# A change to a kernel

A Trainium2 kernel in Tile. Each change is traced through the code before it is run; then its result is given, and at the end why.

## The inputs

From the reference program:

~~~python
kernel_name = 'mk_decoder_postln_d1_seqx_r4_25ef60'
~~~

The reference program's inputs, by name, type and shape:

~~~text
x: float32 [32, 256, 256]
ctx_1024: float32 [32, 256, 256]
L0_attn_W_in: float32 [1024, 256]
L0_attn_b_in: float32 [1024]
L0_attn_conv_w: float32 [512, 1, 3]
L0_attn_conv_b: float32 [512]
L0_attn_W_x: float32 [96, 512]
L0_attn_W_dt: float32 [512, 64]
L0_attn_b_dt: float32 [512]
L0_attn_A_log: float32 [512, 16]
L0_attn_W_out: float32 [256, 512]
L0_attn_b_out: float32 [256]
L0_xattn_w_q: float32 [256, 256]
L0_xattn_b_q: float32 [256]
L0_xattn_w_k: float32 [256, 256]
L0_xattn_b_k: float32 [256]
L0_xattn_w_v: float32 [256, 256]
L0_xattn_b_v: float32 [256]
L0_xattn_w_o: float32 [256, 256]
L0_xattn_b_o: float32 [256]
L0_ffn_w1: float32 [8, 256, 704]
L0_ffn_w3: float32 [8, 256, 704]
L0_ffn_w2: float32 [8, 704, 256]
~~~

## The kernel

This version passes the check below. Parts that the changes do not touch are left out, as marked.

~~~python
from contextlib import ExitStack
import concourse.bass as bass
import concourse.tile as tile
from concourse import mybir
from concourse.masks import make_identity
from concourse._compat import with_exitstack
F32 = mybir.dt.float32
AF = mybir.ActivationFunctionType
ALU = mybir.AluOpType
AX = mybir.AxisListType
PSUM = bass.MemoryType.PSUM
DRAM = bass.MemoryType.DRAM
P = 128
B, L, D = 32, 256, 256
DI, NS, DTR = 512, 16, 64
NDC = DI // P
CHUNK = 64
NL = 8
DL = 16
NQ = NS // NL
GB = 2
STRIP = DL * GB
NBLK = DI // STRIP
NJ = P // STRIP
STEPS = B * NBLK
AHEAD = 3
HBUFS = 6
RING = 6
H, DK = 16, 16
NG = 4
XP = DTR + 1 + 2 * NS
E, FF = 8, 704
NFC = 6
CT = L // E
LANDING = 4.5
PATIENCE = 15.0
MARGIN = 0.5
EPS = 1e-5
class Clock:
    def __init__(self):
        self.at = {"PE": 0.0, "ACT": 0.0, "DVE": 0.0, "POOL": 0.0, "SP": 0.0}
        self.base = 0.0
        self.now = 0.0
    def spend(self, engine, us, after=0.0):
        self.at[engine] = max(self.at[engine], after, self.base) + us
        return self.at[engine] + 0.3
class Chain:
    def __init__(self, gen, lag):
        self.gen, self.lag, self.over = gen, lag, False
        self.ready, self.engine = 0.0, "SP"
    def time(self):
        t = self.ready() if callable(self.ready) else self.ready
        return t if t is None or self.engine != "DVE" else t + MARGIN
    def step(self, clock, base):
        clock.base = base
        try:
            self.ready, self.engine = next(self.gen)
        except StopIteration:
            self.over = True
def in_order(clock, chains):
    while True:
        live = [(c, c.time()) for c in chains if not c.over]
        if not live:
            return
        able = [(max(t, clock.at[c.engine]), t + c.lag, n, c) for n, (c, t) in enumerate(live)
                if t is not None]
        assert able, "no chain can go on"
        first = min(able)
        rivals = [x for x in able if x[3].engine == first[3].engine and x[0] <= first[0] + 0.15]
        start, _, _, c = min(rivals, key=lambda x: x[1:3])
        clock.now = max(clock.now, start)
        c.step(clock, start)
@with_exitstack
def decoder_kernel(ctx: ExitStack, tc: tile.TileContext, a: dict, out: bass.AP):
    nc = tc.nc
    clock = Clock()
    spend = clock.spend
    cpool = ctx.enter_context(tc.tile_pool(name="const", bufs=1))
    dram = ctx.enter_context(tc.tile_pool(name="dram", bufs=1, space=DRAM))
    ident = cpool.tile([P, P], F32, name="ident")
    make_identity(nc, ident)
    power = cpool.tile([P, 2, 1], F32, name="power")
    nc.gpsimd.memset(power, -0.5)
    x2d = dram.tile([B, L, D], F32, name="x2d")
    ph = ctx
    ph.enter_context(tc.manual_schedule())
    wp = ph.enter_context(tc.tile_pool(name="w", bufs=1))
    keep = ph.enter_context(tc.tile_pool(name="keep", bufs=1))
    unit1 = ph.enter_context(tc.tile_pool(name="unit1", bufs=1))
    unit2 = ph.enter_context(tc.tile_pool(name="unit2", bufs=2))
    unit3 = ph.enter_context(tc.tile_pool(name="unit3", bufs=3))
    esp = ph.enter_context(tc.tile_pool(name="esp", bufs=4))
    ldp = ph.enter_context(tc.tile_pool(name="ldp", bufs=AHEAD + 1))
    hp = ph.enter_context(tc.tile_pool(name="hp", bufs=HBUFS))
    small = ph.enter_context(tc.tile_pool(name="small", bufs=4))
    bcd = ph.enter_context(tc.tile_pool(name="bcd", bufs=2, space=DRAM))
    ps_bu = ph.enter_context(tc.tile_pool(name="ps_bu", bufs=1, space=PSUM))
    ps_mm = ph.enter_context(tc.tile_pool(name="ps_mm", bufs=RING, space=PSUM))
    xs, x1s, cts = {}, {}, {}
    def load_x(b):
        xs[b] = unit2.tile([P, 2, D], F32, tag="x", name=f"x_{b}")
        nc.sync.dma_start(xs[b], a["x"][b].rearrange("(t p) d -> p t d", p=P))
        xs_at[b] = clock.now + LANDING
    def load_x1(b):
        x1s[b] = unit2.tile([P, 2, D], F32, tag="x1", name=f"x1_{b}")
        nc.sync.dma_start(x1s[b], a["x"][b].rearrange("(t p) d -> p t d", p=P))
    def load_ctx(b):
        cts[b] = unit1.tile([P, 2, L], F32, tag="ctxT", name=f"ctxT_{b}")
        nc.sync.dma_start(cts[b], a["ctxT"][b].rearrange("(k p) t -> p k t", p=P))
    def weight(name, rows, cols):
        t = wp.tile([P, rows // P, cols], F32, name=name)
        nc.sync.dma_start(t, a[name].rearrange("(k p) c -> p k c", p=P))
        return t
    def column(name, cols):
        t = wp.tile([P, cols], F32, name=name)
        nc.sync.dma_start(t, a[name])
        return t
    def row(name):
        t = wp.tile([P, D], F32, name=name)
        nc.sync.dma_start(t, a[name].partition_broadcast(P))
        return t
    w_in = weight("w_in", D, 2 * DI)
    b_in = column("b_in", 2 * NDC)
    conv_w = column("conv_w", NDC * 3)
    conv_b = column("conv_b", NDC)
    w_x = wp.tile([P, NDC, XP], F32, name="w_x")
    nc.gpsimd.memset(w_x[:, :, DTR : DTR + 1], 0.0)
    src = a["w_x"].rearrange("(k p) c -> p k c", p=P)
    nc.sync.dma_start(w_x[:, :, :DTR], src[:, :, :DTR])
    nc.sync.dma_start(w_x[:, :, DTR + 1 :], src[:, :, DTR:])
    w_dt = wp.tile([DTR + 1, DI], F32, name="w_dt")
    nc.sync.dma_start(w_dt[:DTR], a["w_dt"])
    for c in range(NDC):
        src = a["b_dt"][:, c : c + 1].rearrange("p o -> o p")
        nc.sync.dma_start(w_dt[DTR:, c * P : (c + 1) * P], src)
    one = wp.tile([P, 1], F32, name="one")
    nc.gpsimd.memset(one, 0.0)
    nc.gpsimd.memset(one[DTR : DTR + 1], 1.0)
    a_neg = wp.tile([P, NJ, GB, NDC * NQ], F32, name="a_neg")
    src = a["a_log"].rearrange("(j r g) (k n) -> j g k r n", r=DL, g=GB, n=NL)
# ... lines 141 to 145 left out
    nc.scalar.activation(a_neg, a_neg, AF.Exp)
    nc.vector.tensor_scalar_mul(a_neg, a_neg, -1.0)
    b_out = row("b_out")
    w_k = weight("w_k", D, NG * P)
    b_k = column("b_k", NG)
    w_v = weight("w_v", D, D)
    w_out = weight("w_out", DI, D)
    w_q = weight("w_q", D, NG * P)
    b_q = column("b_q", NG)
    w_o = weight("w_o", D, D)
    b_o = row("b_o")
    b_v = wp.tile([P, 2, 1], F32, name="b_v")
    nc.sync.dma_start(b_v, a["b_v"].rearrange("(k p o) -> p k o", p=P, o=1))
    xpad = keep.tile([P, NDC, L + 2], F32, name="xpad")
    for i in range(2):
        nc.vector.tensor_scalar_mul(xpad[:, :, i], b_in[:, :NDC], -1.0)
    for k in range(3):
        t = small.tile([P, NDC], F32, tag="ln_st", name="tap_b")
# ... lines 164 to 166 left out
    taps = keep.tile([P, NDC * 3, P], F32, name="taps")
# ... lines 168 to 170 left out
    for i in range(3):
        t = keep.tile([P, GB, NQ, L], F32, name=f"da_{i}")
        nc.gpsimd.memset(t, 0.0)
        das.append(t)
    sel_y = keep.tile([P, GB, STRIP], F32, name="sel_y")
    nc.gpsimd.memset(sel_y, 0.0)
    for g in range(GB):
        at = sel_y[:, g].rearrange("p (r g) -> p g r", g=GB)[:, g]
        nc.gpsimd.memset(at, 1.0)
        for base, sign in ((0, 1), (NL - 1, -1)):
# ... lines 181 to 189 left out
    sel_b = keep.tile([XP - NS, NQ, P], F32, name="sel_b")
# ... lines 191 to 196 left out
        base=-DTR - 1,
# ... lines 198 to 200 left out
    v = keep.tile([P, 2, H, 32], F32, name="v")
    nc.gpsimd.memset(v, 0.0)
    nc.gpsimd.memset(v[:, :, :, DK : DK + 1], 1.0)
    mpad = keep.tile([P, 2, NG, P], F32, name="mpad")
    nc.gpsimd.memset(mpad, 0.0)
    asking = []
    free = [0.0] * RING
    def take(n, rank, t):
        asking.append(rank)
        def when():
            if len(free) < n or min(asking) < rank:
                return None
            return max(t, sorted(free)[n - 1])
        yield when, "PE"
        asking.remove(rank)
        free.sort()
        del free[:n]
    def done(n, t):
        free.extend(n * [t])
    def bank(name):
        return ps_mm.tile([P, 2 * L], F32, tag="mm", name=name)
    bv = unit1.tile([P, 2, P], F32, tag="xT", name="bv")
    nc.vector.tensor_copy(bv, b_v.to_broadcast([P, 2, P]))
    ps = bank("ps_bv")
    for k in range(2):
        nc.tensor.matmul(ps[:, :D], bv[:, k, :], w_o[:, k, :], start=(k == 0), stop=(k == 1))
    nc.vector.tensor_tensor(b_o, ps[:, :D], b_o, ALU.add)
    MM = 0.43
    EV = {1: 0.47, 2: 0.6, 4: 1.06}
    VE = {1: 0.41, 2: 0.69}
    GP = {1: 0.7, 2: 1.27, 4: 2.36}
    def layernorm(tiles, t):
        n = len(tiles)
        mv = small.tile([P, n, 2], F32, tag="ln_mv", name="ln_mv")
        for i, x in enumerate(tiles):
            st = small.tile([P, 6], F32, tag="ln_st", name="ln_st")
# ... lines 237 to 239 left out
        rstd = small.tile([P, n, 1], F32, tag="ln_rstd", name="ln_rstd")
        nc.gpsimd.tensor_scalar_add(rstd, mv[:, :, 1:2], EPS)
        nc.gpsimd.tensor_tensor(rstd, rstd, power[:, :n, :], ALU.pow)
        off = small.tile([P, n, 1], F32, tag="ln_off", name="ln_off")
# ... lines 244 to 250 left out
        return spend("ACT", 0.6 * n)
    def transposes(src):
        ps = bank("ps_tr").rearrange("p (k t n) -> p k t n", k=2, t=2)
        for k in range(2):
            for t in range(2):
                nc.tensor.transpose(ps[:, k, t, :], src[:, t, k * P : (k + 1) * P], ident)
        return ps.rearrange("p k t n -> p k (t n)"), spend("PE", 0.6)
    def product(name, lefts, rights):
        ps = bank(name).rearrange("p (j n) -> p j n", j=2)
        for j in range(2):
            terms = list(zip(lefts(j), rights(j)))
            for k, (l, r) in enumerate(terms):
                nc.tensor.matmul(ps[:, j, :], l, r, start=(k == 0), stop=(k == len(terms) - 1))
        return ps, spend("PE", 2 * len(terms) * MM)
    def biased(dst, f, bias, ps, c2, first=0):
        for c in (2 * c2, 2 * c2 + 1):
            nc.scalar.activation(
                dst[:, c], ps[:, c % 2], f, bias=bias[:, first + c : first + c + 1]
            )
        return spend("ACT", 2 * EV[1])
    xs_at, xps, dds, sress, bcds, ygs, spread, silus = {}, {}, {}, {}, {}, {}, {}, []
    gated, stored = {}, []
    def exps():
        nc.scalar.preload_act_table_set("natural_log_exp_and_others")
        spend("ACT", 1.28)
    def pre(b):
        yield from take(1, 3, xs_at[b])
        ps, t = transposes(xs.pop(b))
        yield t, "ACT"
        xT = unit1.tile([P, 2, L], F32, tag="xT", name=f"xT_{b}")
# ... lines 281 to 283 left out
        def project(m2):
            return product(
                "ps_in",
                lambda j: [w_in[:, k, (2 * m2 + j) * P : (2 * m2 + j + 1) * P] for k in range(2)],
                lambda j: [xT[:, k, :] for k in range(2)],
            )
# ... lines 290 to 298 left out
        for m2, (ps, t) in enumerate(pss):
# ... lines 300 to 305 left out
        sres = unit3.tile([P, NDC, L], F32, tag="sres", name=f"sres_{b}")
# ... lines 307 to 314 left out
        for c2 in range(2):
# ... lines 316 to 320 left out
            pss.append(ps)
            yield t - 0.3, "PE" if c2 == 0 else "ACT"
        spend("ACT", 1.28)
        u = unit1.tile([P, NDC, L], F32, tag="u", name=f"u_{b}")
        for c2 in range(2):
            t = biased(u, AF.Silu, conv_b, pss[c2], c2)
            done(1, t)
        nc.scalar.activation(sres, sres, AF.Silu)
        spend("ACT", EV[4])
        sress[b] = sres
# ... lines 331 to 333 left out
        yield from take(1, 3, t)
        ps = bank("ps_x")[:, :L]
        for k in range(NDC):
            nc.tensor.matmul(
# ... lines 338 to 340 left out
        xp = unit2.tile([P, L], F32, tag="xp", name=f"xp_{b}")
# ... lines 342 to 344 left out
        xps[b] = xp
        bcds[b] = bcd.tile([NS, L], F32, tag="bcd", name=f"bcd_{b}")
# ... lines 347 to 359 left out
        z = unit1.tile([P, NDC, L], F32, tag="delta", name=f"delta_{b}")
        e = unit1.tile([P, NDC, L], F32, tag="e", name=f"ez_{b}")
        for c2, (ps, t) in enumerate(pss):
# ... lines 363 to 367 left out
        nc.scalar.activation(e, e, AF.Exp, scale=-1.0)
        yield spend("ACT", EV[4]), "POOL"
        for h in range(2):
            cc = slice(2 * h, 2 * h + 2)
            lost = unit1.tile([P, 2, L], F32, tag="xT", name=f"lost_{b}")
            nc.gpsimd.tensor_scalar(lost, e[:, cc], 1.0, -1.0, op0=ALU.add, op1=ALU.add)
            nc.gpsimd.tensor_tensor(lost, e[:, cc], lost, ALU.subtract)
            nc.gpsimd.tensor_tensor(z[:, cc], z[:, cc], lost, ALU.add)
            yield spend("POOL", 3 * GP[2]), "POOL" if h == 0 else "ACT"
        nc.scalar.activation(e, e, AF.Ln, bias=1.0)
        yield spend("ACT", EV[4]), "POOL"
        nc.gpsimd.tensor_tensor(z, z, e, ALU.add)
# ... lines 380 to 382 left out
        dds[b] = bcd.tile([2, DI, L], F32, tag="dd", name=f"dd_{b}")
# ... lines 384 to 388 left out
        nc.sync.dma_start(dds[b][1].rearrange("(c p) t -> p c t", p=P), u)
        spread[b] = t + 3.0
    def pres():
        for b in range(B):
            yield from pre(b)
        while silus:
            silus.pop(0)()
    loads, lds_at, c_bcs, b_bcs, das_of, bus, hs = {}, {}, {}, {}, {}, {}, {}
    decayed, recurred, summable = {}, {}, {}
    h_free = [0.0] * HBUFS
    def load_step(i):
        b, k = divmod(i, NBLK)
        t = ldp.tile([P, 2, GB, L], F32, tag="ld", name=f"ld_{b}_{k}")
        for s in range(2):
            src = dds[b][s, k * STRIP : (k + 1) * STRIP].rearrange("(r g) t -> r (g t)", g=GB)
            nc.sync.dma_start(
                t[:, s].rearrange("p g t -> p (g t)"),
                src.unsqueeze(1).to_broadcast([DL, NL, GB * L]),
            )
        loads[i] = t
        lds_at[i] = clock.now + LANDING
    def load_c(b):
        t = unit2.tile([P, NQ, L], F32, tag="c_bc", name=f"c_bc_{b}")
        for q in range(NQ):
            src = bcds[b][q * NL : (q + 1) * NL]
            nc.sync.dma_start(t[:, q], src.unsqueeze(0).to_broadcast([DL, NL, L]))
        c_bcs[b] = t
    def spread_b(b):
        t = ps_bu.tile([P, NQ, L], F32, tag="b_bc", name=f"b_bc_{b}")
        xp = xps.pop(b)
        for q in range(NQ):
            nc.tensor.matmul(t[:, q, :], sel_b[:, q, :], xp[: XP - NS], start=True, stop=True)
        b_bcs[b] = t, spend("PE", NQ * MM)
# ... lines 422 to 440 left out
    def scan():
# ... lines 442 to 445 left out
        for i in range(STEPS):
# ... lines 447 to 450 left out
            yield max(lds_at[i], b_bcs[b][1], recurred.get(i - 1, 0.0) - 0.3 - MARGIN), "DVE"
            b_bc = b_bcs[b][0]
            for g in range(GB):
                if g:
                    yield t - 0.3 - MARGIN, "DVE"
                bu = ps_bu.tile([P, NQ, L], F32, tag="bu", name="bu")
                nc.vector.tensor_tensor(
                    bu, loads[i][:, 1, g].unsqueeze(1).to_broadcast([P, NQ, L]), b_bc, ALU.mult
                )
                t = spend("DVE", 0.66)
                if g == GB - 1:
                    del loads[i]
                    if k == NBLK - 1 and b + 1 < B:
                        yield t, "PE"
                        spread_b(b + 1)
                t -= 0.3 + MARGIN
                if g == 0:
                    yield lambda: (
                        max(t, decayed[i], min(h_free)) if i in decayed and h_free else None
                    ), "DVE"
                    h_free.sort()
                    del h_free[0]
                    h = hs[i] = hp.tile([P, GB, NQ, L], F32, tag="h", name="h")
                else:
                    yield t, "DVE"
                nc.vector.tensor_tensor_scan(
                    h[:, g].rearrange("p q t -> p (q t)"),
                    das_of[i][:, g].rearrange("p q t -> p (q t)"),
                    bu.rearrange("p q t -> p (q t)"),
                    0.0,
                    op0=ALU.mult,
                    op1=ALU.add,
                )
                t = spend("DVE", 1.17)
            del das_of[i]
            recurred[i] = t
    def weighted():
        for i in range(STEPS):
            yield lambda: recurred.get(i), "POOL"
            c_bc = c_bcs[i // NBLK].unsqueeze(1).to_broadcast([P, GB, NQ, L])
            nc.gpsimd.tensor_tensor(hs[i], hs[i], c_bc, ALU.mult)
            summable[i] = spend("POOL", GP[4])
    def sums():
        for i in range(NJ - 1, STEPS, NJ):
# ... lines 495 to 510 left out
            t = spend("PE", GB * NQ * MM + 0.3)
            h_free.extend(NJ * [t])
            for j in range(NJ):
                del hs[i - j]
            yield t, "DVE"
            if c == 0:
                ygs[b] = unit2.tile([P, NDC, L], F32, tag="yg", name=f"yg_{b}")
# ... lines 518 to 520 left out
            if c == NDC - 1:
                gated[b] = t
    kts, x1Ts, attended, oSs, ending = {}, {}, [], [], []
    def keys():
        for b in range(B):
            load_ctx(b)
            t0 = clock.now + LANDING
            yield lambda: max(t0, attended[-1] if b else 0.0) if len(attended) >= b else None, "PE"
            ctxT = cts.pop(b)
            kT = unit1.tile([P, NG, L], F32, tag="kT", name=f"kT_{b}")
            for g2 in range(2):
                yield from take(1, 4, t0)
                ps, t = product(
                    "ps_qk",
                    lambda j: [
                        w_k[:, k, (2 * g2 + j) * P : (2 * g2 + j + 1) * P] for k in range(2)
                    ],
                    lambda j: [ctxT[:, k, :] for k in range(2)],
                )
                yield t, "ACT"
                t = biased(kT, AF.Identity, b_k, ps, g2)
                done(1, t)
            yield from take(1, 4, t0)
            ps, t = product(
                "ps_v",
                lambda t: [ctxT[:, k, t * P : (t + 1) * P] for k in range(2)],
                lambda t: [w_v[:, k, :] for k in range(2)],
            )
            yield t, "ACT"
            nc.scalar.copy(v[:, :, :, :DK], ps.rearrange("p t (h d) -> p t h d", d=DK))
            t = spend("ACT", EV[2])
            done(1, t)
            kts[b] = kT, t
    def mixes():
        for b in range(B):
            if b >= 2:
                yield lambda: stored[b - 2] + 3.0 if len(stored) >= b - 1 else None, "SP"
            load_x1(b)
            yield clock.now + LANDING, "POOL"
            x1 = x1s[b]
            nc.gpsimd.tensor_tensor(
                x1, x1, b_out.unsqueeze(1).to_broadcast([P, 2, D]), ALU.add
            )
            spend("POOL", GP[2])
            yield lambda: gated.get(b), "PE"
            yield from take(1, 2, gated[b])
            yg = ygs.pop(b)
            ps, t = product(
                "ps_out",
                lambda t: [yg[:, k, t * P : (t + 1) * P] for k in range(NDC)],
                lambda t: [w_out[:, k, :] for k in range(NDC)],
            )
            yield t, "DVE"
            nc.vector.tensor_tensor(x1, ps, x1, ALU.add)
            t = spend("DVE", VE[2])
            done(1, t)
            t = yield from layernorm([x1[:, t, :] for t in range(2)], t)
            yield lambda: None if x1Ts else t, "PE"
            yield from take(1, 2, t)
            ps, t = transposes(x1)
            yield t, "ACT"
            x1T = unit1.tile([P, 2, L], F32, tag="x1T", name=f"x1T_{b}")
            nc.scalar.copy(x1T, ps)
            t = spend("ACT", EV[2])
            done(1, t)
            x1Ts[b] = x1T, t
            yield t, "POOL"
            nc.gpsimd.tensor_tensor(x1, x1, b_o.unsqueeze(1).to_broadcast([P, 2, D]), ALU.add)
            spend("POOL", GP[2])
    def attn(b):
        yield lambda: x1Ts[b][1] if b in x1Ts else None, "PE"
        x1, (x1T, tx) = x1s.pop(b), x1Ts[b]
        qT = unit1.tile([P, NG, L], F32, tag="qT", name=f"qT_{b}")
        for g2 in range(2):
            yield from take(1, 2, tx)
            ps, t = product(
                "ps_qk",
                lambda j: [w_q[:, k, (2 * g2 + j) * P : (2 * g2 + j + 1) * P] for k in range(2)],
                lambda j: [x1T[:, k, :] for k in range(2)],
            )
            yield t, "ACT"
            tq = biased(qT, AF.Identity, b_q, ps, g2)
            done(1, tq)
        del x1Ts[b]
        yield lambda: max(tq, kts[b][1]) if b in kts else None, "PE"
        kT = kts.pop(b)[0]
        def scores(g, left, right):
            ss = [bank("s").rearrange("p (t n) -> p t n", t=2) for _ in range(4)]
            for t in range(2):
                for j in range(4):
                    r = 32 * j
                    nc.tensor.matmul(
                        ss[j][:, t, :],
                        left[r : r + 32, g, t * P : (t + 1) * P],
                        right[r : r + 32, g, :],
                        start=True,
                        stop=True,
                    )
            return ss, spend("PE", 2 * MM + 0.5)
        t = tq
        for g in range(NG):
            yield from take(4, 2, tq)
            ss, ts = scores(g, qT, kT)
            for j, s in enumerate(ss):
                yield ts, "DVE"
                nc.vector.tensor_reduce(mpad[:, :, g, 32 * j + DK], s, AX.X, ALU.max)
                t = spend("DVE", VE[2])
                done(1, t)
        for g2 in range(2):
            yield from take(1, 2, t)
            ps = bank("ps_m").rearrange("p (j t n) -> p j t n", j=2, t=2)
            for j in range(2):
                for n in range(2):
                    nc.tensor.transpose(ps[:, j, n, :], mpad[:, n, 2 * g2 + j, :], ident)
            yield spend("PE", 0.6), "DVE"
            q2 = qT[:, 2 * g2 : 2 * g2 + 2, :]
            nc.vector.tensor_tensor(q2, q2, ps.rearrange("p j t n -> p j (t n)"), ALU.subtract)
            tq = spend("DVE", VE[2])
            done(1, tq)
        def attend(g, ess):
            oT = bank("ps_oT")[:, :L]
            for k in range(2):
                for j in range(4):
                    nc.tensor.matmul(
                        oT[32 * j : 32 * j + 32, :],
                        v[:, k, 4 * g + j, :],
                        ess[j][:, k, :],
                        start=(k == 0),
                        stop=(k == 1),
                        tile_position=(0, 32 * j),
                        skip_group_check=True,
                    )
            return oT, spend("PE", 2 * MM + 0.3)
        last, oS, te = None, None, 0.0
        for g in range(NG + 1):
            if g < NG:
                yield from take(4, 2, tq)
                ss, ts = scores(g, kT, qT)
            if g:
                yield from take(1, 0, te)
                oT, to = attend(g - 1, last)
            if g < NG:
                ess = []
                for s in ss:
                    yield ts, "ACT"
                    es = esp.tile([P, 2, L], F32, tag="es", name="es")
                    nc.scalar.activation(es, s, AF.Exp, scale=1.0 / DK**0.5)
                    ess.append(es)
                    te = spend("ACT", EV[2])
                    done(1, te)
                last = ess
            else:
                attended.append(to)
            if g:
                if g % 2:
                    yield lambda: None if oSs else to, "ACT"
                    oS = unit1.tile([P, 2, L], F32, tag="oT", name="oS")
# ... lines 678 to 685 left out
    def finishes():
        for b in range(B):
            yield from finish(b)
    def finish(b):
        att = unit1.tile([P, 2, H, DK], F32, tag="att", name=f"att_{b}")
        HH = H // 2
        for g2 in range(2):
# ... lines 693 to 702 left out
            rec = small.tile([P, 2, HH, 1], F32, tag="rec", name="rec")
# ... lines 704 to 714 left out
        ps, t = transposes(att.rearrange("p t h d -> p t (h d)"))
        yield t, "ACT"
        aT = unit1.tile([P, 2, L], F32, tag="aT", name=f"aT_{b}")
# ... lines 718 to 721 left out
        ps, t = product(
            "ps_o",
            lambda t: [aT[:, k, t * P : (t + 1) * P] for k in range(2)],
            lambda t: [w_o[:, k, :] for k in range(2)],
        )
# ... lines 727 to 734 left out
    def attns():
        for b in range(B):
            yield from attn(b)
    REST = FF - (NFC - 1) * P
    FOUR = P // CT
    LATE = 2
    UNITS = [
# ... lines 742 to 747 left out
    class Buffers:
        def __init__(self, own):
            self.own, self.units = own, []
            self.free = {"w13": [0.0, 0.0], "w2": [0.0] if own else 3 * [0.0]}
        def w13(self):
            if self.own:
                t = unit2.tile([P, 2, FF], F32, tag="w13", name="w13")
                return [t[:, k] for k in range(2)]
            return [ldp.tile([P, FF], F32, tag="ld", name="w13y") for _ in range(2)]
        def w2(self):
            if self.own:
                t = unit1.tile([P, NFC, D], F32, tag="w2", name="w2")
                return [t[:, :3], t[:, 3:]]
            return [hp.tile([P, 3, D], F32, tag="h", name="w2y") for _ in range(2)]
        def h(self, u, n):
            m = 2 * L // n
            if self.own:
                t = unit1.tile([P, 3 * m, n], F32, tag="h_ff", name=f"h_{u}")
                return [t[:, b * m : b * m + m, :] for b in range(3)]
            return [
                unit1.tile([P, m, n], F32, tag=tag, name=f"h_{tag}_{u}")
                for tag in ("u", "delta", "e")
            ]
        def x(self, u):
            pool, tag = (unit2, "xe") if self.own else (unit3, "sres")
            return pool.tile([P, 2, D], F32, tag=tag, name=f"xe_{u}")
        def xT(self, u):
            tag = "x2T" if self.own else "xT"
            return unit1.tile([P, 2, 2, P], F32, tag=tag, name=f"x2T_{u}")
    def fetches(bufs, kind):
        n = 0
        yield lambda: 0.0 if bufs.own or len(gated) == B else None, "SP"
        while todo or n < len(bufs.units):
            if n == len(bufs.units):
                bufs.units.append(todo.pop(0))
            u = bufs.units[n]
            n += 1
            for which in ("w1", "w3") if kind == "w13" else ("w2",):
                for e in sorted(set(UNITS[u][1])):
                    yield lambda: min(bufs.free[kind]) if bufs.free[kind] else None, "SP"
                    bufs.free[kind].remove(min(bufs.free[kind]))
                    if kind == "w13":
                        t = bufs.w13()
                        for k in range(2):
                            nc.sync.dma_start(t[k], a[which][e, k * P : (k + 1) * P])
                    else:
                        t = bufs.w2()
                        src = a["w2"][e, : 3 * P].rearrange("(k p) d -> p k d", p=P)
                        nc.sync.dma_start(t[0], src)
                        src = a["w2"][e, 3 * P : 5 * P].rearrange("(k p) d -> p k d", p=P)
                        nc.sync.dma_start(t[1][:, :2, :], src)
                        nc.sync.dma_start(t[1][:REST, 2, :], a["w2"][e, 5 * P :])
                    w_tiles[u, which, e] = t
                    w_at[u, which, e] = clock.now + 2 * LANDING
    def rows_of(t, u, j):
        (b, e) = UNITS[u][0][j], UNITS[u][1][j]
        return t[b : b + FOUR, CT * e : CT * (e + 1), :]
    def load_xe(bufs, u):
        xes[u] = bufs.x(u)
        for j in range(2):
            nc.sync.dma_start(xes[u][:, j, :], rows_of(x2d, u, j))
        x_at[u] = clock.now + LANDING
    def input_of(u):
        last = UNITS[u][0][1] + FOUR - 1
        return stored[last] + 3.0 if len(stored) > last else None
    def expert_unit(bufs, u, follower):
# ... lines 814 to 818 left out
        FS = [(e, f) for e in ee for f in range(NFC - 1)] + [(e, NFC - 1) for e in ee]
# ... lines 820 to 824 left out
        ps = bank("ps_xe").rearrange("p (k e n) -> p k e n", k=2, e=2)
# ... lines 826 to 831 left out
        tx = spend("ACT", EV[2])
# ... lines 833 to 848 left out
        def weights(which, b):
            need = [(u, which, FS[m_in * b + i][0]) for i in range(m_in)]
            return lambda: max(w_at[x] for x in need) if all(x in w_at for x in need) else None
        def parts(b):
            if m_in * b + m_in <= len(FS) - len(ee):
                return [(P, 0, m_in)]
            return [(P, 0, m_in - len(ee)), (REST, m_in - len(ee), m_in)]
# ... lines 856 to 871 left out
        def silu():
            for b in range(3):
                for m, i, j in parts(b):
                    nc.scalar.activation(h[b][:m, i:j, :], h[b][:m, i:j, :], AF.Silu)
            th.append(spend("ACT", 2.4))
# ... lines 877 to 931 left out
    def units(bufs):
        n = 0
        while todo or n < len(bufs.units):
            yield lambda: 0.0 if n < len(bufs.units) or not todo else None, "SP"
            if n < len(bufs.units):
                u = bufs.units[n]
                n += 1
                follower = lambda: bufs.units[n] if n < len(bufs.units) else None
                yield from expert_unit(bufs, u, follower)
    load_x(0)
    xs_at[0] = LANDING
    chains = [
# ... lines 944 to 949 left out
        Chain(finishes(), -3.0),
        Chain(pres(), 1.0),
        Chain(keys(), 1.5),
    ]
    for own in (True, False):
        bufs = Buffers(own)
        chains += [Chain(fetches(bufs, "w13"), 0.0), Chain(fetches(bufs, "w2"), 0.0)]
        chains += [Chain(units(bufs), 3.0)]
    in_order(clock, chains)
def _laid_out(i):
    import numpy as np
    def heads(w):
        p = np.zeros((H, 32) + w.shape[1:], w.dtype)
        p[:, :DK] = w.reshape((H, DK) + w.shape[1:])
        return p
    def columns(v):
        v = v.reshape(-1, P, int(np.prod(v.shape[1:], dtype=int)))
        return v.transpose(1, 0, 2).reshape(P, -1)
    b_k = heads(i["L0_xattn_b_k"])
    b_k[:, DK] = 1.0
    return {
        "x": i["x"],
        "ctxT": i["ctx_1024"].transpose(0, 2, 1),
        "w_in": i["L0_attn_W_in"].T,
        "b_in": columns(i["L0_attn_b_in"]),
        "conv_w": columns(i["L0_attn_conv_w"]),
        "conv_b": columns(i["L0_attn_conv_b"]),
        "w_x": i["L0_attn_W_x"].T,
        "w_dt": i["L0_attn_W_dt"].T,
        "b_dt": columns(i["L0_attn_b_dt"]),
        "a_log": columns(i["L0_attn_A_log"]),
        "w_out": i["L0_attn_W_out"].T,
        "b_out": i["L0_attn_b_out"],
        "w_q": heads(i["L0_xattn_w_q"]).reshape(NG * P, D).T,
        "b_q": columns(heads(i["L0_xattn_b_q"]).reshape(-1)),
        "w_k": heads(i["L0_xattn_w_k"]).reshape(NG * P, D).T,
        "b_k": columns(b_k.reshape(-1)),
        "w_v": i["L0_xattn_w_v"].T,
        "b_v": i["L0_xattn_b_v"],
        "w_o": i["L0_xattn_w_o"].T,
        "b_o": i["L0_xattn_b_o"],
        "w1": i["L0_ffn_w1"],
        "w3": i["L0_ffn_w3"],
        "w2": i["L0_ffn_w2"],
    }
def kernel(**inputs):
# ... lines 996 to 1000 left out
    for name, v in _laid_out({k: np.asarray(v) for k, v in inputs.items()}).items():
        v = np.ascontiguousarray(v)
        arrays[f"in_{name}"] = v
        aps[name] = nc.dram_tensor(
            f"in_{name}", v.shape, mybir.dt.from_np(v.dtype), kind="ExternalInput"
        ).ap()
    out = nc.dram_tensor("out", (B, L, D), F32, kind="ExternalOutput").ap()
# ... lines 1008 to 1012 left out
~~~

## The check

Each version is built for the chip and then run in the instruction-level simulator with its race detector on. The run must end, and the outputs must be finite and agree with the reference within bounds. A version can fail by a data race, a semaphore race, a deadlock, NaN or inf, wrong values, a read of memory that it has not written, or a refusal by the build. The simulator fills memory that was never written with NaN and refuses most reads of bytes that still belong to an earlier tile. Tile gives a tile its slot at its first write; tiles of one tag take their slots in the order in which the code first writes them, while other ready work may be reordered; a deadlock over slots is found when the kernel is built.

## Change 1, to the kernel above

~~~diff
--- before.py
+++ after.py
@@ -25,7 +25,7 @@
 STEPS = B * NBLK
 AHEAD = 3
 HBUFS = 6
-RING = 6
+RING = 5
 H, DK = 16, 16
 NG = 4
 XP = DTR + 1 + 2 * NS
@@ -119,6 +119,19 @@
         t = wp.tile([P, D], F32, name=name)
         nc.sync.dma_start(t, a[name].partition_broadcast(P))
         return t
+    def heads(n):
+        w = wp.tile([P, 2, D], F32, name="w_" + n)
+        src = a["w_" + n].rearrange("(k p) (h c) -> p k h c", p=P, c=32)
+        for k in range(2):
+            dst = w[:, k].rearrange("p (h c) -> p h c", c=DK)
+            nc.sync.dma_start(dst, src[:, k, :, :DK])
+        bias = wp.tile([P, 2], F32, name="b_" + n)
+        for h in range(H):
+            r = DK * (h % 8)
+            j = 32 * (h % 4)
+            src = a["b_" + n][j : j + DK, h // 4 : h // 4 + 1]
+            nc.sync.dma_start(bias[r : r + DK, h // 8 : h // 8 + 1], src)
+        return w, bias
     w_in = weight("w_in", D, 2 * DI)
     b_in = column("b_in", 2 * NDC)
     conv_w = column("conv_w", NDC * 3)
@@ -146,12 +159,10 @@
     nc.scalar.activation(a_neg, a_neg, AF.Exp)
     nc.vector.tensor_scalar_mul(a_neg, a_neg, -1.0)
     b_out = row("b_out")
-    w_k = weight("w_k", D, NG * P)
-    b_k = column("b_k", NG)
+    w_k, b_k = heads("k")
     w_v = weight("w_v", D, D)
     w_out = weight("w_out", DI, D)
-    w_q = weight("w_q", D, NG * P)
-    b_q = column("b_q", NG)
+    w_q, b_q = heads("q")
     w_o = weight("w_o", D, D)
     b_o = row("b_o")
     b_v = wp.tile([P, 2, 1], F32, name="b_v")
@@ -201,8 +212,10 @@
     v = keep.tile([P, 2, H, 32], F32, name="v")
     nc.gpsimd.memset(v, 0.0)
     nc.gpsimd.memset(v[:, :, :, DK : DK + 1], 1.0)
-    mpad = keep.tile([P, 2, NG, P], F32, name="mpad")
-    nc.gpsimd.memset(mpad, 0.0)
+    kT = keep.tile([P, NG, L], F32, name="kT")
+    nc.gpsimd.memset(kT, 1.0)
+    qT = keep.tile([P, NG, L], F32, name="qT")
+    tops = keep.tile([P, 2, H], F32, name="tops")
     asking = []
     free = [0.0] * RING
     def take(n, rank, t):
@@ -215,6 +228,12 @@
         asking.remove(rank)
         free.sort()
         del free[:n]
+    def more(n):
+        if sum(t <= clock.now for t in free) < n or len(asking) > 1 and min(asking) < 2:
+            return 0
+        free.sort()
+        del free[:n]
+        return n
     def done(n, t):
         free.extend(n * [t])
     def bank(name):
@@ -225,7 +244,7 @@
     for k in range(2):
         nc.tensor.matmul(ps[:, :D], bv[:, k, :], w_o[:, k, :], start=(k == 0), stop=(k == 1))
     nc.vector.tensor_tensor(b_o, ps[:, :D], b_o, ALU.add)
-    MM = 0.43
+    MM = 0.47
     EV = {1: 0.47, 2: 0.6, 4: 1.06}
     VE = {1: 0.41, 2: 0.69}
     GP = {1: 0.7, 2: 1.27, 4: 2.36}
@@ -268,7 +287,7 @@
                 dst[:, c], ps[:, c % 2], f, bias=bias[:, first + c : first + c + 1]
             )
         return spend("ACT", 2 * EV[1])
-    xs_at, xps, dds, sress, bcds, ygs, spread, silus = {}, {}, {}, {}, {}, {}, {}, []
+    xs_at, xps, dds, sress, bcds, ygs, us, spread, silus = {}, {}, {}, {}, {}, {}, {}, {}, []
     gated, stored = {}, []
     def exps():
         nc.scalar.preload_act_table_set("natural_log_exp_and_others")
@@ -321,16 +340,20 @@
             pss.append(ps)
             yield t - 0.3, "PE" if c2 == 0 else "ACT"
         spend("ACT", 1.28)
-        u = unit1.tile([P, NDC, L], F32, tag="u", name=f"u_{b}")
+        u = unit2.tile([P, NDC, L], F32, tag="u", name=f"u_{b}")
         for c2 in range(2):
             t = biased(u, AF.Silu, conv_b, pss[c2], c2)
             done(1, t)
+        us[b] = u, t
         nc.scalar.activation(sres, sres, AF.Silu)
         spend("ACT", EV[4])
         sress[b] = sres
         while silus:
             silus.pop(0)()
         exps()
+    def sizes(b):
+        yield lambda: us[b][1] if b in us else None, "PE"
+        u, t = us[b]
         yield from take(1, 3, t)
         ps = bank("ps_x")[:, :L]
         for k in range(NDC):
@@ -367,13 +390,12 @@
             done(1, t)
         nc.scalar.activation(e, e, AF.Exp, scale=-1.0)
         yield spend("ACT", EV[4]), "POOL"
-        for h in range(2):
-            cc = slice(2 * h, 2 * h + 2)
-            lost = unit1.tile([P, 2, L], F32, tag="xT", name=f"lost_{b}")
-            nc.gpsimd.tensor_scalar(lost, e[:, cc], 1.0, -1.0, op0=ALU.add, op1=ALU.add)
-            nc.gpsimd.tensor_tensor(lost, e[:, cc], lost, ALU.subtract)
-            nc.gpsimd.tensor_tensor(z[:, cc], z[:, cc], lost, ALU.add)
-            yield spend("POOL", 3 * GP[2]), "POOL" if h == 0 else "ACT"
+        for c in range(NDC):
+            lost = unit1.tile([P, L], F32, tag="lost", name=f"lost_{b}")
+            nc.gpsimd.tensor_scalar(lost, e[:, c], 1.0, -1.0, op0=ALU.add, op1=ALU.add)
+            nc.gpsimd.tensor_tensor(lost, e[:, c], lost, ALU.subtract)
+            nc.gpsimd.tensor_tensor(z[:, c], z[:, c], lost, ALU.add)
+            yield spend("POOL", 3 * GP[1]), "POOL" if c < NDC - 1 else "ACT"
         nc.scalar.activation(e, e, AF.Ln, bias=1.0)
         yield spend("ACT", EV[4]), "POOL"
         nc.gpsimd.tensor_tensor(z, z, e, ALU.add)
@@ -388,8 +410,13 @@
         yield t, "SP"
         nc.sync.dma_start(dds[b][1].rearrange("(c p) t -> p c t", p=P), u)
         spread[b] = t + 3.0
+        del us[b]
+    def steps():
+        for b in range(B):
+            yield from sizes(b)
     def pres():
         for b in range(B):
+            yield lambda: 0.0 if len(us) < 2 else None, "PE"
             yield from pre(b)
         while silus:
             silus.pop(0)()
@@ -450,40 +477,32 @@
                 load_step(i + AHEAD)
             yield max(lds_at[i], b_bcs[b][1], recurred.get(i - 1, 0.0) - 0.3 - MARGIN), "DVE"
             b_bc = b_bcs[b][0]
-            for g in range(GB):
-                if g:
-                    yield t - 0.3 - MARGIN, "DVE"
-                bu = ps_bu.tile([P, NQ, L], F32, tag="bu", name="bu")
-                nc.vector.tensor_tensor(
-                    bu, loads[i][:, 1, g].unsqueeze(1).to_broadcast([P, NQ, L]), b_bc, ALU.mult
-                )
-                t = spend("DVE", 0.66)
-                if g == GB - 1:
-                    del loads[i]
-                    if k == NBLK - 1 and b + 1 < B:
-                        yield t, "PE"
-                        spread_b(b + 1)
-                t -= 0.3 + MARGIN
-                if g == 0:
-                    yield lambda: (
-                        max(t, decayed[i], min(h_free)) if i in decayed and h_free else None
-                    ), "DVE"
-                    h_free.sort()
-                    del h_free[0]
-                    h = hs[i] = hp.tile([P, GB, NQ, L], F32, tag="h", name="h")
-                else:
-                    yield t, "DVE"
-                nc.vector.tensor_tensor_scan(
-                    h[:, g].rearrange("p q t -> p (q t)"),
-                    das_of[i][:, g].rearrange("p q t -> p (q t)"),
-                    bu.rearrange("p q t -> p (q t)"),
-                    0.0,
-                    op0=ALU.mult,
-                    op1=ALU.add,
-                )
-                t = spend("DVE", 1.17)
-            del das_of[i]
-            recurred[i] = t
+            bu = ps_bu.tile([P, GB, NQ, L], F32, tag="bu", name="bu")
+            nc.vector.tensor_tensor(
+                bu,
+                loads[i][:, 1].unsqueeze(2).to_broadcast([P, GB, NQ, L]),
+                b_bc.unsqueeze(1).to_broadcast([P, GB, NQ, L]),
+                ALU.mult,
+            )
+            t = spend("DVE", 1.23)
+            if k == NBLK - 1 and b + 1 < B:
+                yield t, "PE"
+                spread_b(b + 1)
+            t -= 0.3 + MARGIN
+            yield lambda: max(t, decayed[i], min(h_free)) if i in decayed and h_free else None, "DVE"
+            del loads[i]
+            h_free.sort()
+            del h_free[0]
+            h = hs[i] = hp.tile([P, GB, NQ, L], F32, tag="h", name="h")
+            nc.vector.tensor_tensor_scan(
+                h.rearrange("p g q t -> p (g q t)"),
+                das_of.pop(i).rearrange("p g q t -> p (g q t)"),
+                bu.rearrange("p g q t -> p (g q t)"),
+                0.0,
+                op0=ALU.mult,
+                op1=ALU.add,
+            )
+            recurred[i] = spend("DVE", 2.29)
     def weighted():
         for i in range(STEPS):
             yield lambda: recurred.get(i), "POOL"
@@ -508,7 +527,7 @@
                             tile_position=(0, 32 * j),
                             skip_group_check=True,
                         )
-            t = spend("PE", GB * NQ * MM + 0.3)
+            t = spend("PE", GB * NQ * MM + 0.1)
             h_free.extend(NJ * [t])
             for j in range(NJ):
                 del hs[i - j]
@@ -521,25 +540,31 @@
             if c == NDC - 1:
                 gated[b] = t
     kts, x1Ts, attended, oSs, ending = {}, {}, [], [], []
+    def spread_heads(dst, flat):
+        for g in range(NG):
+            for j in range(4):
+                h = 4 * g + j
+                r = DK * (h % 8)
+                nc.sync.dma_start(dst[32 * j : 32 * j + DK, g, :], flat[r : r + DK, h // 8, :])
     def keys():
         for b in range(B):
             load_ctx(b)
             t0 = clock.now + LANDING
             yield lambda: max(t0, attended[-1] if b else 0.0) if len(attended) >= b else None, "PE"
             ctxT = cts.pop(b)
-            kT = unit1.tile([P, NG, L], F32, tag="kT", name=f"kT_{b}")
-            for g2 in range(2):
-                yield from take(1, 4, t0)
-                ps, t = product(
-                    "ps_qk",
-                    lambda j: [
-                        w_k[:, k, (2 * g2 + j) * P : (2 * g2 + j + 1) * P] for k in range(2)
-                    ],
-                    lambda j: [ctxT[:, k, :] for k in range(2)],
-                )
-                yield t, "ACT"
-                t = biased(kT, AF.Identity, b_k, ps, g2)
-                done(1, t)
+            yield from take(1, 4, t0)
+            ps, t = product(
+                "ps_qk",
+                lambda j: [w_k[:, k, j * P : (j + 1) * P] for k in range(2)],
+                lambda j: [ctxT[:, k, :] for k in range(2)],
+            )
+            yield t, "ACT"
+            flat = unit1.tile([P, 2, L], F32, tag="k_flat", name=f"k_flat_{b}")
+            tk = biased(flat, AF.Identity, b_k, ps, 0)
+            done(1, tk)
+            yield tk, "SP"
+            spread_heads(kT, flat)
+            tk = clock.now + LANDING
             yield from take(1, 4, t0)
             ps, t = product(
                 "ps_v",
@@ -550,7 +575,7 @@
             nc.scalar.copy(v[:, :, :, :DK], ps.rearrange("p t (h d) -> p t h d", d=DK))
             t = spend("ACT", EV[2])
             done(1, t)
-            kts[b] = kT, t
+            kts[b] = max(t, tk)
     def mixes():
         for b in range(B):
             if b >= 2:
@@ -590,53 +615,61 @@
     def attn(b):
         yield lambda: x1Ts[b][1] if b in x1Ts else None, "PE"
         x1, (x1T, tx) = x1s.pop(b), x1Ts[b]
-        qT = unit1.tile([P, NG, L], F32, tag="qT", name=f"qT_{b}")
-        for g2 in range(2):
-            yield from take(1, 2, tx)
-            ps, t = product(
-                "ps_qk",
-                lambda j: [w_q[:, k, (2 * g2 + j) * P : (2 * g2 + j + 1) * P] for k in range(2)],
-                lambda j: [x1T[:, k, :] for k in range(2)],
-            )
-            yield t, "ACT"
-            tq = biased(qT, AF.Identity, b_q, ps, g2)
-            done(1, tq)
+        yield from take(1, 2, tx)
+        ps, t = product(
+            "ps_qk",
+            lambda j: [w_q[:, k, j * P : (j + 1) * P] for k in range(2)],
+            lambda j: [x1T[:, k, :] for k in range(2)],
+        )
+        yield t, "ACT"
+        flat = unit1.tile([P, 2, L], F32, tag="q_flat", name=f"q_flat_{b}")
+        tq = biased(flat, AF.Identity, b_q, ps, 0)
+        done(1, tq)
+        yield tq, "SP"
+        spread_heads(qT, flat)
+        tq = clock.now + LANDING
         del x1Ts[b]
-        yield lambda: max(tq, kts[b][1]) if b in kts else None, "PE"
-        kT = kts.pop(b)[0]
-        def scores(g, left, right):
-            ss = [bank("s").rearrange("p (t n) -> p t n", t=2) for _ in range(4)]
+        yield lambda: max(tq, kts[b]) if b in kts else None, "PE"
+        def scores(heads, left, right, n):
+            ss = [bank("s").rearrange("p (t n) -> p t n", t=2) for _ in heads]
             for t in range(2):
-                for j in range(4):
-                    r = 32 * j
+                for h, s in zip(heads, ss):
+                    g, r = h // 4, 32 * (h % 4)
                     nc.tensor.matmul(
-                        ss[j][:, t, :],
-                        left[r : r + 32, g, t * P : (t + 1) * P],
-                        right[r : r + 32, g, :],
+                        s[:, t, :],
+                        left[r : r + n, g, t * P : (t + 1) * P],
+                        right[r : r + n, g, :],
                         start=True,
                         stop=True,
                     )
-            return ss, spend("PE", 2 * MM + 0.5)
-        t = tq
-        for g in range(NG):
-            yield from take(4, 2, tq)
-            ss, ts = scores(g, qT, kT)
-            for j, s in enumerate(ss):
+            return ss, spend("PE", 2 * MM + 0.2)
+        h = 0
+        while h < H:
+            yield from take(2, 2, tq)
+            n = 2 + more(2 if h % 4 == 0 else 0)
+            ss, ts = scores(range(h, h + n), qT, kT, DK)
+            for s in ss:
                 yield ts, "DVE"
-                nc.vector.tensor_reduce(mpad[:, :, g, 32 * j + DK], s, AX.X, ALU.max)
+                nc.vector.tensor_reduce(tops[:, :, h], s, AX.X, ALU.max)
                 t = spend("DVE", VE[2])
                 done(1, t)
-        for g2 in range(2):
-            yield from take(1, 2, t)
-            ps = bank("ps_m").rearrange("p (j t n) -> p j t n", j=2, t=2)
-            for j in range(2):
-                for n in range(2):
-                    nc.tensor.transpose(ps[:, j, n, :], mpad[:, n, 2 * g2 + j, :], ident)
-            yield spend("PE", 0.6), "DVE"
-            q2 = qT[:, 2 * g2 : 2 * g2 + 2, :]
-            nc.vector.tensor_tensor(q2, q2, ps.rearrange("p j t n -> p j (t n)"), ALU.subtract)
-            tq = spend("DVE", VE[2])
-            done(1, tq)
+                h += 1
+        yield from take(1, 2, t)
+        ps = bank("ps_m")[: 2 * H, :P]
+        nc.tensor.transpose(ps, tops.rearrange("p t h -> p (t h)"), ident)
+        yield spend("PE", 0.2), "ACT"
+        rows = unit1.tile([2 * H, P], F32, tag="rows", name=f"rows_{b}")
+        nc.scalar.activation(rows, ps, AF.Identity, scale=-1.0)
+        t = spend("ACT", 0.35)
+        done(1, t)
+        yield t, "SP"
+        for t in range(2):
+            for g in range(NG):
+                for j in range(4):
+                    h = t * H + 4 * g + j
+                    r = 32 * j + DK
+                    nc.sync.dma_start(qT[r : r + 1, g, t * P : (t + 1) * P], rows[h : h + 1, :])
+        tq = clock.now + LANDING
         def attend(g, ess):
             oT = bank("ps_oT")[:, :L]
             for k in range(2):
@@ -650,17 +683,18 @@
                         tile_position=(0, 32 * j),
                         skip_group_check=True,
                     )
-            return oT, spend("PE", 2 * MM + 0.3)
+            return oT, spend("PE", 2 * MM + 0.15)
         last, oS, te = None, None, 0.0
         for g in range(NG + 1):
-            if g < NG:
-                yield from take(4, 2, tq)
-                ss, ts = scores(g, kT, qT)
-            if g:
-                yield from take(1, 0, te)
-                oT, to = attend(g - 1, last)
-            if g < NG:
-                ess = []
+            ess = []
+            while g < NG and len(ess) < 4:
+                yield from take(2, 2, tq)
+                n = 2 + more(0 if ess else 2)
+                h = 4 * g + len(ess)
+                ss, ts = scores(range(h, h + n), kT, qT, DK + 1)
+                if g and not ess:
+                    yield from take(1, 0, te)
+                    oT, to = attend(g - 1, last)
                 for s in ss:
                     yield ts, "ACT"
                     es = esp.tile([P, 2, L], F32, tag="es", name="es")
@@ -668,8 +702,10 @@
                     ess.append(es)
                     te = spend("ACT", EV[2])
                     done(1, te)
-                last = ess
-            else:
+            last, before = ess, last
+            if g == NG:
+                yield from take(1, 2, te)
+                oT, to = attend(g - 1, before)
                 attended.append(to)
             if g:
                 if g % 2:
@@ -765,8 +801,8 @@
                 t = unit1.tile([P, 3 * m, n], F32, tag="h_ff", name=f"h_{u}")
                 return [t[:, b * m : b * m + m, :] for b in range(3)]
             return [
-                unit1.tile([P, m, n], F32, tag=tag, name=f"h_{tag}_{u}")
-                for tag in ("u", "delta", "e")
+                pool.tile([P, m, n], F32, tag=tag, name=f"h_{tag}_{u}")
+                for pool, tag in ((unit1, "delta"), (unit1, "e"), (unit2, "u"))
             ]
         def x(self, u):
             pool, tag = (unit2, "xe") if self.own else (unit3, "sres")
@@ -949,6 +985,7 @@
         Chain(attns(), -3.0),
         Chain(finishes(), -3.0),
         Chain(pres(), 1.0),
+        Chain(steps(), 0.5),
         Chain(keys(), 1.5),
     ]
     for own in (True, False):
~~~

### Trace

**Step 1. Inventory of the diff.**
- `RING` 6 → 5: `ps_mm` and the `free` list.
- `heads(n)`: packed `w_k`/`w_q` [P,2,256] and `b_k`/`b_q` [P,2].
- `mpad` goes; `kT`, `qT` move to `keep`; `tops` is new.
- `more(n)`: optional bank claim. `MM` and several `spend` values change, which affects order only.
- `u` moves to `unit2`; `pre` is split into `pre` and `sizes`, joined by `us`.
- `lost` becomes [P,L] under its own tag.
- `scan`: one `bu` [P,2,2,256], one scan over 1024 elements.
- `keys`/`attn`: `k_flat`, `q_flat`, `spread_heads`, `rows`; scores take 2 or 4 banks; `attend` is placed anew.
- `Buffers.h`: pools for u, delta, e. A `Chain(steps(), 0.5)`.

**Step 2. PSUM space.** `bu` is 2·2·256·4 = 4096 bytes, two banks. `b_bc` is 2048 bytes, one bank. The ring has 5. Total 8 of 8, which is why `RING` fell.

**Step 3. Packed weights.** Source `w_k` is [256,512]; `(h c)` with c=32 gives 16 heads, and `:DK` keeps 16 columns. The destination column is 16h+c, so head 9 is at 144, in block j=1, output row 16. Bias for h=9: source rows 32·1..48, column 2; destination rows 16..32, column 1. Both equal r=DK·(h%8), column h//8. For h=0 and h=15 the rows are 0 and 112, columns 0 and 1. All 128 rows of both bias columns are written before `biased` reads them.

**Step 4. Spread heads.** h=0: `flat[0:16,0]` to `dst[0:16,0]`. h=9: g=2, j=1, `flat[16:32,1]` to `dst[32:48,2]`. h=15: `flat[112:128,1]` to `dst[96:112,3]`. The partition step stays in dim 0, as the Trainium skill's DMA page requires. Could a second batch overwrite `kT` too early in program order? `keys` waits for `len(attended) >= b`, appended only after the last scores and attend of the previous batch, and Tile turns that order into waits.

**Step 5. Unwritten rows of `qT`.** `qT` has no memset. The first pass reads `[r : r + 16]`, filled by the spread. The second reads `DK + 1` = 17 rows; row r+16 comes from the `rows` DMAs, for all g, j and both halves t. Rows 17..31 are never read. For `kT`, row r+16 is 1.0 from the memset, and the spread never touches it.

**Step 6. The maxima.** `tops[:, :, h]` is [P,2] and `s` is [P,2,256]; the reduction leaves [P,2]. All 16 heads are written: h goes 0,2 or 0,4, and `more(2 if h % 4 == 0 else 0)` prevents passing 16. The transpose of [128,32] gives [32,128], row t·16+h. The DMA uses `t * H + 4 * g + j`, the same row. Scale −1 gives −max, as the old subtraction from a zero row did. The product adds 1·(−max) before Exp. The values agree.

**Step 7. Row tiles and banks.** Heads in one chunk sit at different row tiles. The Trainium skill's PSUM page says different row tiles must not write one bank at once. Each head has its own `bank("s")`, and both t halves of a head use one row tile, so no bank gets two of them.

**Step 8. The merged scan.** `loads[i][:, 1].unsqueeze(2)` is [P,2,1,256] broadcast to [P,2,2,256]; `b_bc` repeats over g. One input is PSUM and the other SBUF, so the one-PSUM-input rule holds; the output is 4-byte. The scan pairs SBUF `da` with PSUM `bu`. Does state leak from g=0 to g=1? Each `da` tile is memset to zero over [GB,NQ,L]. The old scan already needed a zero at t=0 of q=1, since it restarted only per g. The writes of `decays` are left out, so whether they spare t=0 of q=0 is not shown. `del loads[i]` now follows the yield that demands `i in decayed`, so `decays` has finished with the entry. At i=0 `recurred.get(-1, 0.0)` is 0. At a middle step such as i=15, `spread_b(1)` comes after the multiply, the last reader of `b_bc`. At i=511, `b + 1 < B` is false.

**Step 9. `es` slots.** For g=1 the first chunk issues scores, then `attend(0, last)`, then the exps that claim the four `es` slots, so the old readers precede them. A second chunk skips attend because `ess` is filled. At g=4 the loop is skipped, `before` is the g=3 list, and `attend(3, before)` runs. No slot cycle here.

**Step 10. Bank accounting.** Two taken plus `more` gives n, and each `s` returns one. At g≥1 attn can hold 4 and ask rank 0 for the fifth. Can another chain hold that one and ask for a further bank? Then no entry is free and `in_order` asserts. With 6 banks the spare one served. The printed claimants `keys`, `mixes` and `ps_x` take one each and free it without another. `pre` collects `pss`, but the take lines for these are left out, as are those of `expert_unit`. This stays open.

**Step 11. How far `pres` runs ahead.** The new gate is `len(us) < 2`. `u` has two slots and `del us[b]` follows the last read, so `u` is safe. `sres` has three slots. After `sizes(1)`, `pre(3)` may start and wants the slot of `sres_0`, whose reader is the gating code in `sums` for batch 0. Before, `pre(3)` came only after all of `pre(2)`. Whether `pre` waits on `gated` is in lines left out; without such a wait the ACT queue could block on work behind it. No printed line closes or proves this.

**Step 12. `Buffers.h`, `lost`.** `u`, `delta` and `e` tags match the pools of the scan tiles. `lost` is written by `tensor_scalar` before use, in order for c=0..3, and z gets every column.

**Step 13. SBUF.** Printed tiles: const 520, weights about 26492, keep 36256, unit1 40448, unit2 46080, sres 12288, esp 8192, ldp 16384, hp 24576, small under 1000: about 212.2 thousand bytes against about 208 KiB. Growth is u +4096, lost +1024, flats +4096, rows +512, tops +128, less mpad 4096 and weights 4096: +1664. It fits on printed tiles by well under 1 KiB; left-out tiles could matter.

**Step 14. Weighing.** The values, shapes and written rows all close. The riskiest new access is the 17-row read of `qT`, closed by the `rows` DMAs to `qT[r : r + 1, ...]`. What remains is possible, not certain: a build-time stall from banks or `sres`, then a space refusal. The forecast is a pass, with deadlock as the main alternative.

Verdict before the run: it passes the check (chance of passing: 68 in 100).

### Result

The version passed the check. It also gave the right result on a Trainium2 chip.

## Why change 1 passed

A near version deadlocked:

~~~text
DeadlockException: Deadlock detected!
Tile k_flat_30_25480 (needed by I-25481, InstActivation from kernel.py::304) is waiting for a slot of tag 'k_flat' of pool 'unit1' (bufs=1); all of that tag's slots are held by h_k_flat_24_25309.
If the tiles on a line above must be live at the same time, raise bufs= for their tag or give some of them another tag.
  line 1077, in kernel: with tile.TileContext(nc) as tc:
~~~

From that version to this one (the hunks that bear on the fault; 6 others are left out):

~~~diff
--- before.py
+++ after.py
@@ -832,6 +802,6 @@
                 return [t[:, b * m : b * m + m, :] for b in range(3)]
             return [
-                unit1.tile([P, m, n], F32, tag=tag, name=f"h_{tag}_{u}")
-                for tag in ("delta", "e", "k_flat")
+                pool.tile([P, m, n], F32, tag=tag, name=f"h_{tag}_{u}")
+                for pool, tag in ((unit1, "delta"), (unit1, "e"), (unit2, "u"))
             ]
         def x(self, u):
~~~

The risky place is `Buffers.h`. When `own` is False, the expert hidden tiles borrow tags from other chains. Here they borrow "delta", "e" and, after this change, "u" from `unit2`. These units start only after `len(gated) == B` in `fetches`. `gated[31]` needs the last scan steps. Their `load_step` reads `dds[b]`, whose second half is stored by the DMA from `u` at the end of `sizes`; `spread` is set after that DMA, though the line that would wait on it is left out. So every decoder tile of "u", "delta" and "e" is already issued, and no later writer from `pre` or `sizes` can ask for those slots.

The near version borrowed "k_flat" instead. `keys` waits on `len(attended) >= b` and never on `gated`, so its later batches can be issued after the expert units begin. The message shows exactly that: `k_flat_30_25480`, needed by the activation I-25481, waits for the one slot that `h_k_flat_24_25309` holds. Likely the holder's remaining users stand behind that activation in an engine's fixed order; the message does not name them. In the printed hunk only the third tag and its pool differ; the six other hunks are not shown. The deciding rule, that a slot is free only once its holder is finished, is in the message; the lifetime gate is in the code. The previous passing kernel borrowed "u" from `unit1` under the same gate.

The trace in hindsight. Right forecast, but step 12 decided too little: it matched pools and never asked whether a borrowed tag still has a writer to come. Its "the pools of the scan tiles" is false: `pre` writes "u", and `sizes` writes "delta" and "e".

Step 13: "weights about 26492" sums to 26508. Printed tiles outside `small` give 211252.

Step 14 calls the 17-row `qT` read riskiest; the slot reuse was. Step 10 says `ps_x` frees its bank, but that line is left out. Steps 8, 10 and 11 rest on left-out lines; the pass settles their doubts about `da`, banks and `sres`, and step 13's space.

To carry over. When a late phase borrows another chain's pool tag under a fixed schedule, check that its start gate implies every earlier user of that tag has been issued; matching pool and size is not enough.
